# Attention inner loop: three-matmul scores for the short key ranges, transposes limited to live keys, and a matching reorder of the ScalarE and VectorE steps

A Trainium2 kernel in raw Bass, reviewed for correctness before it was run.

## The reference

~~~python
import numpy as np
import jax
import jax.numpy as jnp
def _softmax(x, axis=-1):
    return jax.nn.softmax(x, axis=axis)
def _gelu(x):
    return jax.nn.gelu(x, approximate=True)
def _silu(x):
    return jax.nn.silu(x)
def _sigmoid(x):
    return jax.nn.sigmoid(x)
def _layernorm(x, axis=-1, eps=1e-05):
    m = jnp.mean(x, axis=axis, keepdims=True)
    v = jnp.var(x, axis=axis, keepdims=True)
    return (x - m) / jnp.sqrt(v + eps)
def _scatter_add(tgt, idx, src, axis=0):
    return tgt.at[idx].add(src)
def _segment_sum(src, seg, n):
    return jax.ops.segment_sum(src, seg, n)
kernel_name = 'mk_macaron_d1_jaxref_r4_9efb2f'
def setup_inputs(seed: int=0):
    np.random.seed(seed)
    _w = jnp.asarray
    def _L0_attn_setup():
        import jax, jax.numpy as jnp
        import numpy as np
        B, S, H = (1, 512, 1024)
        NH = 32
        QK_NOPE, QK_ROPE, V_DIM = (128, 64, 128)
        Q_LORA, KV_LORA = (384, 128)
        EPS = 1e-06
        def _rms_norm(x, w):
            return x * jax.lax.rsqrt(jnp.mean(x * x, axis=-1, keepdims=True) + EPS) * w
        def _rope_cos_sin(seqlen, dim):
            freqs = 1.0 / 10000.0 ** (jnp.arange(0, dim, 2, dtype=jnp.float32) / dim)
            t = jnp.arange(seqlen, dtype=jnp.float32)
            ang = jnp.outer(t, freqs)
            return (jnp.cos(ang), jnp.sin(ang))
        def _apply_rope(x, cos, sin):
            x1 = x[..., 0::2]
            x2 = x[..., 1::2]
            r1 = x1 * cos - x2 * sin
            r2 = x1 * sin + x2 * cos
            return jnp.stack([r1, r2], axis=-1).reshape(x.shape)
        key = jax.random.key(seed)
        ks = jax.random.split(key, 7)
        s = 0.02
        return {'x': jax.random.normal(ks[0], (B, S, H), jnp.float32), 'wq_a': jax.random.normal(ks[1], (Q_LORA, H), jnp.float32) * s, 'q_norm_w': jnp.ones((Q_LORA,), jnp.float32), 'wq_b': jax.random.normal(ks[2], (NH * (QK_NOPE + QK_ROPE), Q_LORA), jnp.float32) * s, 'wkv_a': jax.random.normal(ks[3], (KV_LORA + QK_ROPE, H), jnp.float32) * s, 'kv_norm_w': jnp.ones((KV_LORA,), jnp.float32), 'wkv_b': jax.random.normal(ks[4], (NH * (QK_NOPE + V_DIM), KV_LORA), jnp.float32) * s, 'wo': jax.random.normal(ks[5], (H, NH * V_DIM), jnp.float32) * s}
    _L0_attn_in = _L0_attn_setup()
    def _L0_ffn_setup():
        import jax, jax.numpy as jnp
        import numpy as np
        B_, S, D = (4, 1024, 1024)
        E, R, O = (8, 16, 1024)
        TOP_K = 2
        SCALING = 8.0 / R
        key = jax.random.key(seed)
        ks = jax.random.split(key, 5)
        x = jax.random.normal(ks[0], (B_, S, D), dtype=jnp.float32)
        router_w = jax.random.normal(ks[1], (E, D), dtype=jnp.float32) * (1.0 / np.sqrt(D))
        router_b = jax.random.normal(ks[2], (E,), dtype=jnp.float32) * 0.01
        A = jax.random.normal(ks[3], (E, R, D), dtype=jnp.float32) * (1.0 / np.sqrt(D))
        Bm = jax.random.normal(ks[4], (E, O, R), dtype=jnp.float32) * 0.02
        return {'x': x, 'router_w': router_w, 'router_b': router_b, 'A': A, 'Bm': Bm}
    _L0_ffn_in = _L0_ffn_setup()
    _d = {'L0_attn_x': _L0_attn_in['x'], 'L0_attn_wq_a': _L0_attn_in['wq_a'], 'L0_attn_q_norm_w': _L0_attn_in['q_norm_w'], 'L0_attn_wq_b': _L0_attn_in['wq_b'], 'L0_attn_wkv_a': _L0_attn_in['wkv_a'], 'L0_attn_kv_norm_w': _L0_attn_in['kv_norm_w'], 'L0_attn_wkv_b': _L0_attn_in['wkv_b'], 'L0_attn_wo': _L0_attn_in['wo'], 'L0_ffn_router_w': _L0_ffn_in['router_w'], 'L0_ffn_router_b': _L0_ffn_in['router_b'], 'L0_ffn_A': _L0_ffn_in['A'], 'L0_ffn_Bm': _L0_ffn_in['Bm']}
    _x0 = _d['L0_attn_x']
    _d['L0_attn_x'] = jax.random.normal(jax.random.fold_in(jax.random.key(seed), 1), (4, 512, 1024), dtype=_x0.dtype)
    del _x0
    return _d
def reference(L0_attn_x, L0_attn_wq_a, L0_attn_q_norm_w, L0_attn_wq_b, L0_attn_wkv_a, L0_attn_kv_norm_w, L0_attn_wkv_b, L0_attn_wo, L0_ffn_router_w, L0_ffn_router_b, L0_ffn_A, L0_ffn_Bm):
    def _L0_attn_ref(x, wq_a, q_norm_w, wq_b, wkv_a, kv_norm_w, wkv_b, wo):
        import jax, jax.numpy as jnp
        import numpy as np
        B, S, H = (1, 512, 1024)
        NH = 32
        QK_NOPE, QK_ROPE, V_DIM = (128, 64, 128)
        Q_LORA, KV_LORA = (384, 128)
        EPS = 1e-06
        def _rms_norm(x, w):
            return x * jax.lax.rsqrt(jnp.mean(x * x, axis=-1, keepdims=True) + EPS) * w
        def _rope_cos_sin(seqlen, dim):
            freqs = 1.0 / 10000.0 ** (jnp.arange(0, dim, 2, dtype=jnp.float32) / dim)
            t = jnp.arange(seqlen, dtype=jnp.float32)
            ang = jnp.outer(t, freqs)
            return (jnp.cos(ang), jnp.sin(ang))
        def _apply_rope(x, cos, sin):
            x1 = x[..., 0::2]
            x2 = x[..., 1::2]
            r1 = x1 * cos - x2 * sin
            r2 = x1 * sin + x2 * cos
            return jnp.stack([r1, r2], axis=-1).reshape(x.shape)
        b, s, _ = x.shape
        cos, sin = _rope_cos_sin(s, QK_ROPE)
        q = _rms_norm(x @ wq_a.T, q_norm_w) @ wq_b.T
        q = q.reshape(b, s, NH, QK_NOPE + QK_ROPE)
        q_nope, q_pe = (q[..., :QK_NOPE], q[..., QK_NOPE:])
        q_pe = _apply_rope(q_pe, cos[None, :, None, :], sin[None, :, None, :])
        kv = x @ wkv_a.T
        kv_c, k_pe = (kv[..., :KV_LORA], kv[..., KV_LORA:])
        k_pe = _apply_rope(k_pe, cos[None, :, :], sin[None, :, :])
        kv_up = _rms_norm(kv_c, kv_norm_w) @ wkv_b.T
        kv_up = kv_up.reshape(b, s, NH, QK_NOPE + V_DIM)
        k_nope, v = (kv_up[..., :QK_NOPE], kv_up[..., QK_NOPE:])
        scale = 1.0 / jnp.sqrt(jnp.float32(QK_NOPE + QK_ROPE))
        scores = (jnp.einsum('bshd,bthd->bhst', q_nope, k_nope) + jnp.einsum('bshd,btd->bhst', q_pe, k_pe)) * scale
        causal = jnp.tril(jnp.ones((s, s), bool))
        scores = jnp.where(causal[None, None], scores, jnp.finfo(scores.dtype).min)
        probs = jax.nn.softmax(scores, axis=-1)
        out = jnp.einsum('bhst,bthd->bshd', probs, v).reshape(b, s, NH * V_DIM)
        return out @ wo.T
    def _L0_ffn_ref(x, router_w, router_b, A, Bm):
        import jax, jax.numpy as jnp
        import numpy as np
        B_, S, D = (4, 1024, 1024)
        E, R, O = (8, 16, 1024)
        TOP_K = 2
        SCALING = 8.0 / R
        flat = x.reshape(-1, x.shape[-1])
        N = flat.shape[0]
        logits = flat @ router_w.T + router_b
        probs = jax.nn.softmax(logits, axis=-1)
        topv, topi = jax.lax.top_k(probs, TOP_K)
        gates = topv / jnp.sum(topv, axis=-1, keepdims=True)
        w = jnp.zeros((N, E), dtype=flat.dtype).at[jnp.arange(N)[:, None], topi].add(gates)
        h = jnp.einsum('nd,erd->ner', flat, A)
        hw = h * w[:, :, None]
        out = jnp.einsum('ner,eor->no', hw, Bm) * SCALING
        return out.reshape(*x.shape[:-1], O)
    x = L0_attn_x
    x = x + 0.5 * _L0_ffn_ref(_layernorm(x, axis=-1), L0_ffn_router_w, L0_ffn_router_b, L0_ffn_A, L0_ffn_Bm)
    x = x + _L0_attn_ref(_layernorm(x, axis=-1), L0_attn_wq_a, L0_attn_q_norm_w, L0_attn_wq_b, L0_attn_wkv_a, L0_attn_kv_norm_w, L0_attn_wkv_b, L0_attn_wo)
    x = x + 0.5 * _L0_ffn_ref(_layernorm(x, axis=-1), L0_ffn_router_w, L0_ffn_router_b, L0_ffn_A, L0_ffn_Bm)
    return x
_drawn_inputs = setup_inputs
def setup_inputs(seed=0):
    import zlib
    import numpy as np
    out = dict(_drawn_inputs(seed))
    spreads = {'L0_attn_q_norm_w': (1.0, 0.6), 'L0_attn_kv_norm_w': (1.0, 0.6)}
    factors = {'L0_attn_wq_a': 8.0, 'L0_attn_wq_b': 8.0, 'L0_ffn_router_b': 8.0}
    for name, (base, spread) in spreads.items():
        noise = np.random.default_rng([zlib.crc32(name.encode()), seed]).standard_normal(out[name].shape)
        drawn = base * np.exp(spread * noise) if base else spread * noise
        out[name] = jnp.asarray(drawn.astype(out[name].dtype))
    for name, factor in factors.items():
        out[name] = (out[name] * factor).astype(out[name].dtype)
    return out
~~~

## The kernel before

This version passed the check below.

Parts that the change does not touch are left out, as marked.

~~~python
from contextlib import ExitStack
import concourse.bass as bass
from concourse import mybir
ALU = mybir.AluOpType
ACT = mybir.ActivationFunctionType
F32 = mybir.dt.float32
F32R = mybir.dt.float32r
AX_X = mybir.AxisListType.X
P = 128
MASKED = -1.0e30
LN_EPS = 1e-5
RMS_EPS = 1e-6
def build_macaron(nc, x, wzkv, qnorm, kvnorm, wqn, wpe, wk, wv, wo, ra, rb, bm,
                  c_ident, c_mask, c_tri, c_tok, c_pos, kept_out, kept_q, out):
    TOK, D = x.shape
    SEQ = c_pos.shape[2]
    NPAIR = TOK // SEQ // 2
    NT = 2 * SEQ // P
    HT = NT // 2
    PAIR = 2 * SEQ
    KD = D // P
    NH, _, QL = wqn.shape
    KQ = QL // P
    L = wk.shape[2]
    RO = c_tok.shape[2]
    ZK = QL + L + RO
    NG = NH // 2
    E = rb.shape[0]
    R = (ra.shape[1] - E) // E
    ER = E * R
    RA = E + ER
    NS = SEQ // P
    HALF = 512
    QSCALE = float((P + RO) ** -0.5)
    FFN_SCALE = 0.5 * 8.0 / R
    xt = x.rearrange("(t p) d -> t p d", p=P)
    outt = out.rearrange("(t p) d -> t p d", p=P)
    wzkv_k = wzkv.rearrange("(k p) n -> p k n", p=P)
    HQ = P // 2
    def keys_of(u, i):
        return max(P, HQ * (4 * u + i + 1))
    def blocks_of(u, i):
        return (4 * u + i) // 2 + 1
    def poff(u, i):
        return P * sum(blocks_of(u, n) for n in range(i))
    F0 = [0, NT, 3 * NT]
    NF = [NT, 2 * NT, NT]
    U0 = [0, 2 * NT, 5 * NT]
    LAT = [True, True, False]
    NPRE = 4
    def lat_pair(s):
# ... lines 52 to 63 left out
    with ExitStack() as ctx:
        def sb(name, shape, dt=F32):
            return ctx.enter_context(nc.sbuf_tensor(name, shape, dt))
        def sem(name):
            return ctx.enter_context(nc.semaphore(name))
        xacc = sb("xacc", [P, NT, D])
        zT = sb("zT", [P, 2, KQ, PAIR], F32R)
        keyT = sb("keyT", [P, 2, PAIR], F32R)
        ropeT = sb("ropeT", [P, 2, PAIR], F32R)
        lat = sb("lat", [P, 2, NT, L], F32R)
        ident = sb("ident", [P, P])
        mask = sb("mask", [P, P])
        tri = sb("tri", [P, E, E])
        tok_tab = sb("tok_tab", [P, NS, 2, RO])
        pos_tab = sb("pos_tab", [P, 2, SEQ])
        qn_bc = sb("qn_bc", [P, QL])
# ... lines 80 to 106 left out
        w_out = arena(0, 2, 2, D)
        pT = arena(4 * D, 2, NS, SEQ)
        w_pe = arena(W0, 2, QL)
        rope_r = arena(W0 + 2 * QL, 2, SEQ)
        w_q = arena(W0 + 2 * QL + 2 * SEQ, 2, 2, QL)
        A0 = W0 + 2 * QL + 2 * SEQ + 4 * QL
        assert A0 + 2 * SEQ == X0
        qT = [arena(A0, 2, PAIR), arena(X0 + 2 * PAIR, 2, PAIR)]
        qst = [arena(X0 + PAIR, PAIR), arena(8 * D, PAIR)]
        oT = arena(X0 + 4 * PAIR, 2, 2, 2, SEQ // 2)
        assert 8 * D + 2 * SEQ == W0
        S0 = 2 * ZK + 2 * L
        S1 = S0 + 3 * SEQ
        S2 = S1 + poff(0, NS) + poff(1, NS)
        stage = views("stage", S2 + 2 * RA + 2 * D, F32)
        NB = 3
# ... lines 123 to 137 left out
        rope_f = stage(S0, 3, SEQ)
        prob = [stage(S1, poff(0, NS)), stage(S1 + poff(0, NS), poff(1, NS))]
        s_wv = stage(S2, 2, L)
        s_wo = stage(S2 + 2 * L, 2, D)
        xpre = sb("xpre", [P, D])
        assert NB * ZK <= S1 - D and 2 * SEQ == D
        stats = sb("stats", [P, 2, 2, 6])
        mom = sb("mom", [P, NT, 4])
        mom_pre = sb("mom_pre", [P, NT, 4])
        lgt = sb("lgt", [P, 3, NT, E])
        rank = sb("rank", [P, NT, E])
        gsc = sb("gsc", [P, 3, NT])
        cmp = sb("cmp", [P, 2, HT, E, E])
        hw = sb("hw", [P, HT, ER])
        ssq = sb("ssq", [P, 2, 2])
        rms = sb("rms", [P, 2])
        rtmp = sb("rtmp", [P, 2, RO])
        negmax = sb("negmax", [P, 2, NS])
        rowsum = sb("rowsum", [P, 2, NS])
        rrec = sb("rrec", [P, 2, NS])
        def pre(t):
            return [xpre[:, :], pos_tab[:, :, :].rearrange("p a n -> p (a n)"), stage(S1 - D, D), s_bm][t]
        def x_of(s, i):
            src = source(s, i)
            return pre(src[1]) if isinstance(src, tuple) else xacc[:, src, :]
        ps = ctx.enter_context(nc.psum_tensor("ps", [P, 8, HALF], F32))
        ZH = ZK // 2
# ... lines 165 to 174 left out
        bt = ps[:, 7, :]
        def by_head(ap):
            return ap.rearrange("p (t h s) -> p h t s", h=2, s=HQ)
        def by_tile(ap):
            return ap.rearrange("p (t s) -> p t s", s=HQ)
        def bank_s(i):
            return ps[:, i % 2, :]
        def bank_t(i):
            return ps[:, 2 + i % 2, :]
        bank_pv = ps[:, 4, :]
        bank_q = ps[:, 5, :]
        def bank_y(j):
            return ps[:, 6 + j % 2, :]
        def bank_m(name, first):
            return bank_y({"m1": 0, "m3": 1}[name]) if first and name in ("m1", "m3") else bank_q
        ident_in = sem("ident_in")
        gate_in = sem("gate_in")
        consts_in = sem("consts_in")
        vec_const = sem("vec_const")
# ... lines 194 to 241 left out
        wq_kept = sem("wq_kept")
        wo_kept = sem("wo_kept")
        q_back = [sem(f"q_back{h}") for h in range(2)]
        o_back = [sem(f"o_back{n}") for n in range(2)]
        wo_in = sem("wo_in")
        wpe_hi = sem("wpe_hi")
        wpe_lo = sem("wpe_lo")
        scores_done = sem("scores_done")
        masked = sem("masked")
        max_ready = sem("max_ready")
        exp_done = sem("exp_done")
        rec_ready = sem("rec_ready")
        prob_ready = sem("prob_ready")
        pt_done = sem("pt_done")
        pt_hi = sem("pt_hi")
        pt_lo = sem("pt_lo")
        q_full = sem("q_full")
        q_act = sem("q_act")
        q_dve = sem("q_dve")
# ... lines 261 to 270 left out
        GATE_STEPS = 11
# ... lines 272 to 285 left out
        EARLY = list(reversed(range(NT)))
# ... lines 287 to 289 left out
        def first_lats(s, i):
            if not LAT[s]:
                return []
            return [{6: [0], 7: [1]}, {14: [0]}][s].get(i, [])
        def slot_n(p, g, k):
            return (p * NG + g) * 4 + k
        def settle(eng):
            eng.sem_inc(settled, 1)
        FILLS = [{
# ... lines 299 to 309 left out
        FIRST = [["pf1", "q2", "m1", "q3", "m3", "m0", "m2", "pe0", "w0", "w1", "q0", "q1"]] \
# ... lines 311 to 326 left out
        BEFORE = [["pe0", "w0", "w1", "q0", "q1", "pe1"]] + [["pe0", "q0", "q1", "pe1"]] * (NPAIR - 1)
        PRO = [counted(names, -len(names), 2 - len(names)) for names in BEFORE]
        FIRST_EV = [counted(names, 0, 0) for names in FIRST]
        PART = SEQ // 2
        EV = [len(q_events(p, False)) for p in range(NPAIR)]
        EVD = [n - 2 for n in EV]
# ... lines 333 to 375 left out
        def _(sp):
# ... lines 377 to 504 left out
            def stack_halves(r, b, used, c0=0, c1=SEQ):
                sp.wait_ge(rope_ready, r)
                settle(sp)
                if used is not None:
                    sp.wait_ge(scores_done, used)
                    settle(sp)
                for h in range(2):
# ... lines 512 to 532 left out
            def store(s, i):
                sp.wait_ge(ffn_added, F0[s] + i + 1)
                sp.dma_start(outt[(s - 1) * NT + i], xacc[:, target(s, i), :]).then_inc(stored[i], 16)
            sp.dma_start(ident[:, :], c_ident).then_inc(ident_in, 16)
            load_x(0, 0)
            load_ra()
# ... lines 539 to 554 left out
            sp.dma_start(kvn_bc[:, :], kvnorm.partition_broadcast(P)).then_inc(consts_in, 16)
            sp.dma_start(tok_tab[:, :, :, :], c_tok.rearrange("p (n r) w -> p n r w", n=NS)).then_inc(consts_in, 16)
            for h in range(2):
                own = slice(HQ * h, HQ * h + HQ)
                sp.dma_start(mask[own, 0:HQ], c_mask[own, own]).then_inc(consts_in, 16)
                sp.dma_start(mask[own, HQ:P], c_mask[0:HQ, HQ:P]).then_inc(consts_in, 16)
            sp.dma_start(pos_tab[:, :, :], c_pos).then_inc(consts_in, 16)
            for n in range(NB, KD):
# ... lines 563 to 600 left out
        def _(pe):
            def products(dst, passes, start=True, stop=True, skip=False):
                for n, (w, m) in enumerate(passes):
                    last = nc.tensor.matmul(dst, w, m, start=start and n == 0,
# ... lines 605 to 639 left out
            def ffn_down(f):
# ... lines 641 to 647 left out
                if before:
                    pe.wait_ge(ffn_added, before)
                t = f % HT
                hT = [hwT[:, part, t * P:(t + 1) * P] for part in range(2)]
# ... lines 652 to 679 left out
            def turn_latents(n):
# ... lines 681 to 684 left out
                for c in range(4):
                    nc.tensor.transpose(bt[:, c * P:(c + 1) * P], zck[:, c * P:(c + 1) * P], ident[:, :])
                nc.tensor.transpose(bkk(n), zck[:, 4 * P:5 * P], ident[:, :]).then_inc(zckt_done, 1)
            def ffn_step(s, i):
                f, u = F0[s] + i, U0[s] + i
# ... lines 690 to 845 left out
            def fill(p, g, name, ev):
# ... lines 847 to 874 left out
                elif name[0] == "m":
                    h, half = int(name[1]) % 2, int(name[1]) // 2
                    pe.wait_ge(wo_in, 32 * (g + 1))
                    nc.tensor.matmul(bank_m(name, ev is FIRST_EV[p]), s_wv[:, h, :],
                                     s_wo[:, h, half * HALF:(half + 1) * HALF],
                                     start=True, stop=True).then_inc(q_full, 1)
                else:
                    h = int(name[1])
                    pe.wait_ge(wq_in, 32 * (g + (1 if ev is PRO[p] else 2)))
                    for c in range(KQ):
                        last = nc.tensor.matmul(bank_q[:, c * P:(c + 1) * P], s_wqn[:, h, c * P:(c + 1) * P],
                                                s_wk[:, h, :], start=True, stop=True)
                    last.then_inc(q_full, 1)
            def scores(p, g, k, i, first, last):
                u, b = k % 2, k // 2
                n = slot_n(p, g, k)
                if i == 0 and u == 0:
                    a, d = q_slot(p, g, b, first, last)
# ... lines 893 to 895 left out
                if first and k == 3 and i == 0:
                    pe.wait_ge(qst_in, 64 * (turns(p, g, b) + 1))
                if not (first and k == 0 and i < 2):
                    pe.wait_ge(exp_done, 4 * n + i - 1)
                elif i == 0:
                    pe.wait_ge(xt_hi, U0[p] + NF[p] + NT)
                    pe.wait_ge(xt_lo, U0[p] + NF[p] + NT)
                qs = slice((4 * u + i) * P, (4 * u + i + 1) * P)
                ks = slice(b * SEQ, b * SEQ + keys_of(u, i))
                dst = bank_s(i)[:, 0:keys_of(u, i)]
                products(dst, three(qT[b][:, 0, qs], qT[b][:, 1, qs], keyT[:, 0, ks], keyT[:, 1, ks])
                         + [(qst[b][:, qs], ropeT[:, 0, ks]), (qst[b][:, qs], ropeT[:, 1, ks])])\
                    .then_inc(scores_done, 1)
            def turn_probs(n, k, i, first):
                u = k % 2
                pe.wait_ge(prob_ready, 4 * n + i + 1)
                if not (first and i < 2):
                    pe.wait_ge(pt_hi, 4 * n + i - 1)
                    pe.wait_ge(pt_lo, 4 * n + i - 1)
                for j in range(blocks_of(u, i)):
                    last = nc.tensor.transpose(bank_t(i)[:, j * P:(j + 1) * P],
                                               prob[u][:, poff(u, i) + j * P:poff(u, i) + (j + 1) * P], ident[:, :])
                last.then_inc(pt_done, 1)
            def values(n, k, first):
                u, b = k % 2, k // 2
                pe.wait_ge(pt_hi, 4 * n + 4)
                pe.wait_ge(pt_lo, 4 * n + 4)
                if not first:
                    pe.wait_ge(o_hi, n)
                    pe.wait_ge(o_lo, n)
                count = blocks_of(u, NS - 1)
                for j in range(count):
                    t = b * NS + j
                    s = slice(max(0, 2 * j - 4 * u) * P, SEQ)
                    last = products(bank_pv[:, s], three(lat[:, 0, t, :], lat[:, 1, t, :], pT[:, 0, j, s], pT[:, 1, j, s]),
                                    start=(j == 0), stop=(j == count - 1))
                last.then_inc(pv_done, 1)
            def output(p, g, k, j, first, last):
# ... lines 934 to 942 left out
                if j == 0:
                    pe.wait_ge(o_hi, slot_n(p, g, k) - 1)
                    pe.wait_ge(o_lo, slot_n(p, g, k) - 1)
                if not (first and k == 2 and j < 2):
                    pe.wait_ge(y_added, n - 1)
# ... lines 948 to 957 left out
            def slot(p, g, k, last=False):
                n, before = slot_n(p, g, k) - 1, (k - 1) % 4
                ev = q_events(p, last)
                scores(p, g, k, 0, False, last)
# ... lines 962 to 1021 left out
            def lat_steps(s):
                for j in range(NT - 1):
                    lat_step(s, j)
            def keep_clock(count, bank):
                for _ in range(count):
                    nc.tensor.matmul(bank[:, 0:P], ident[:, :], ident[:, :], start=True, stop=True)
# ... lines 1028 to 1052 left out
        def _(act):
            def hi(dst, src):
                return nc.scalar.activation(dst, src, ACT.Copy)
            def split_ra(n):
                act.wait_ge(ra_in, 16 * (n + 1))
                hi(w_ra[:, :, 0, :], s_ra).then_inc(ra_hi, 1)
            def split_bm(n):
                act.wait_ge(bm_in, 16 * (n + 1))
                hi(w_bm[:, 0], s_bm).then_inc(bm_hi, 1)
            def normalise(u, src, m):
                act.wait_ge(ln_rstd, u + 1)
# ... lines 1064 to 1072 left out
            def turned_x(u):
                act.wait_ge(xt_done, u + 1)
                hi(xnT[:, u % 2, 0, :], bx(u)).then_inc(xt_hi, 1)
            def turned_ffn(s, i):
                if i >= 2:
# ... lines 1078 to 1085 left out
            def keep_h(f):
                act.wait_ge(h_done, f + 1)
                if f >= 2:
                    act.wait_ge(h_added, f - 1)
                hi(h_parts[f % 2], bh).then_inc(h_read, 1)
            def lat_weights(n):
                buf = n % KD % NB
                before = len(range(buf, KD, NB)) * (n // KD) + n % KD // NB
                act.wait_ge(wl_in[buf], 16 * (before + 1))
                hi(w_lat[:, 0, n % KD, :], s_lat[:, buf, :]).then_inc(wl_hi, 1)
            def gates(c):
                act.wait_ge(gate_chain, c * GATE_STEPS + 3)
                ts = slice((c % 2) * HT, (c % 2 + 1) * HT)
                nc.scalar.activation(lgt[:, 1, ts], lgt[:, 0, ts], ACT.Exp).then_inc(gate_exp, 1)
            def turned_h(c):
                act.wait_ge(hwt_done, c + 1)
                if c:
                    act.wait_ge(ffn_done, HT * c)
                hi(hwT[:, 0, :], bhw).then_inc(hwt_hi, 1)
            def keep_latents(n):
                act.wait_ge(zk_half, n + 1)
# ... lines 1107 to 1110 left out
                for half in range(2):
                    if half:
                        act.wait_ge(zk_done, n + 1)
                    hi(zr[:, half * ZH:(half + 1) * ZH], bzs[half]).then_inc(z_read, 1)
            def squares(n):
                if n:
# ... lines 1117 to 1125 left out
            def latents(n):
                t = n % NT
                act.wait_ge(zckt_done, n + 1)
                ts = slice(t * P, (t + 1) * P)
                hi(lat[:, 0, t, :], zck[:, QL:QL + L]).then_inc(lat_hi, 1)
                hi(zT[:, 0, :, ts], bt[:, 0:QL].rearrange("p (k t) -> p k t", k=KQ)).then_inc(lat_hi, 1)
                hi(keyT[:, 0, ts], bt[:, QL:QL + P]).then_inc(lat_hi, 1)
                hi(ropeT[:, 0, ts], bkk(n)).then_inc(lat_hi, 1)
            def ffn_step(s, i):
                c = (F0[s] + i) // HT
# ... lines 1136 to 1184 left out
            def first_body(s):
                p = lat_pair(s)
                n = p * NT + NT - 1
                ev = q_events(p, False, True)
                def turn(k, i):
                    turned(slot_n(p, 0, k), k, i)
                def fills(*names):
                    for name in names:
                        if name in ev:
                            read_fill(p, 0, name, ev, True)
                keep_latents(n - 1)
                squares(n - 1)
                latents(n - 2)
                read_fill(p, 0, "q0", PRO[p])
                latents(n - 1)
                read_fill(p, 0, "q1", PRO[p])
                exps(p, 0, 0, 0)
                exps(p, 0, 0, 1)
                keep_latents(n)
                squares(n)
                exps(p, 0, 0, 2)
                exps(p, 0, 0, 3)
                read_fill(p, 0, "pe1", PRO[p])
                exps(p, 0, 1, 0)
                exps(p, 0, 1, 1)
                turn(0, 0)
                turn(0, 1)
                latents(n)
                turn(0, 2)
                turn(0, 3)
                fills("pf1")
                exps(p, 0, 1, 2)
                exps(p, 0, 1, 3)
                valued(slot_n(p, 0, 0), 0)
                fills("q2")
                turn(1, 0)
                turn(1, 1)
                fills("m1")
                turn(1, 2)
                turn(1, 3)
                fills("q3", "m3")
                if p > 0:
                    q_weights_back(1, 0)
                    q_weights_back(1, 1)
                valued(slot_n(p, 0, 1), 1)
                fills("m0")
                exps(p, 0, 2, 0)
                exps(p, 0, 2, 1)
                split_wpe(p, 1)
                exps(p, 0, 2, 2)
                fills("m2")
                exps(p, 0, 2, 3)
                if p > 0:
                    fills("pe0")
                turn(2, 0)
                turn(2, 1)
                if p == 0:
                    fills("pe0")
                turn(2, 2)
                turn(2, 3)
                fills("w0")
                exps(p, 0, 3, 0)
                exps(p, 0, 3, 1)
                fills("w1")
                valued(slot_n(p, 0, 2), 2)
                exps(p, 0, 3, 2)
                fills("q0")
                exps(p, 0, 3, 3)
                fills("q1")
            def q_weights_back(g, h):
                act.dma_start(w_q[:, h].bitcast(F32), kept_q[bass.ds(g, 1), :, h].rearrange("a p s n -> p (a s) n"))\
# ... lines 1256 to 1260 left out
            def read_fill(p, g, name, ev, first=False):
                a, d = ev[name]
                act.wait_ge(q_full, qbase(p, g) + a + 1)
                if name[0] == "q":
                    b, h = int(name[1]) // 2, int(name[1]) % 2
                    dst, src = by_head(qT[b][:, 0, :])[:, h], by_tile(bank_q)
                elif name[0] == "p":
                    if name == "pe0" and ev is not PRO[p]:
# ... lines 1269 to 1274 left out
                    h, half = int(name[1]) % 2, int(name[1]) // 2
                    if name in ("m0", "m2") and not first:
                        act.wait_ge(wo_kept, 16 * g)
                    dst, src = w_out[:, h, 0, half * HALF:(half + 1) * HALF], bank_m(name, first)
                else:
                    if name == "w0" and ev is not PRO[p]:
                        act.wait_ge(wq_kept, 16 * (g + 1))
                    dst, src = w_q[:, int(name[1]), 0, :], bank_q[:, 0:QL]
                hi(dst, src).then_inc(q_act, 1)
            def exps(p, g, k, i):
                n = slot_n(p, g, k)
                act.wait_ge(max_ready, 4 * n + i + 1)
                u = k % 2
                w = keys_of(u, i)
                nc.scalar.activation(prob[u][:, poff(u, i):poff(u, i) + w], bank_s(i)[:, 0:w], ACT.Exp,
                                     bias=negmax[:, k % 2, i:i + 1],
                                     accum_out=rowsum[:, k % 2, i:i + 1]).then_inc(exp_done, 1)
            def turned(n, k, i):
                count = blocks_of(k % 2, i)
                act.wait_ge(pt_done, 4 * n + i + 1)
                hi(pT[:, 0, 0:count, i * P:(i + 1) * P],
                   bank_t(i)[:, 0:count * P].rearrange("p (j s) -> p j s", s=P)).then_inc(pt_hi, 1)
            def valued(n, k):
                act.wait_ge(pv_done, n + 1)
                hi(oT[:, k % 2, 0].rearrange("p h (t s) -> p h t s", s=HQ), by_head(bank_pv)).then_inc(o_hi, 1)
            def split_wpe(p, g):
                act.wait_ge(wpe_in, 16 * (p * NG + g + 1))
                hi(w_pe[:, 0, :], s_wpe.rearrange("p k n -> p (k n)")).then_inc(wpe_hi, 1)
            def body(p, g, last=False):
                ev = q_events(p, last)
                def fills(k, place):
                    name = fill_at(p, place, k)
                    if name in ev:
                        read_fill(p, g, name, ev)
                for k in range(4):
                    n, before = slot_n(p, g, k) - 1, (k - 1) % 4
                    fills(k, "front")
                    exps(p, g, k, 0)
                    exps(p, g, k, 1)
                    turned(n, before, 0)
                    turned(n, before, 1)
                    fills(k, "output")
                    turned(n, before, 2)
                    exps(p, g, k, 2)
                    fills(k, "second")
                    if k == 1 and p > 0:
                        out_weights(p, g, 0)
                    turned(n, before, 3)
                    exps(p, g, k, 3)
                    fills(k, "first")
                    if k == 1 and not last:
                        split_wpe(p, g + 1)
                    fills(k, "third")
                    if k == 1 and p > 0 and not last:
                        q_weights_back(g + 1, 0)
                        q_weights_back(g + 1, 1)
                    valued(n, before)
                    fills(k, "values")
                    if k == 1 and p > 0:
                        out_weights(p, g, 1)
            def drained(p, s):
                n = all_slots(p) - 1
                for i in range(NS):
                    turned(n, 3, i)
                norm_ffn(s, 0)
                act.wait_ge(qst_in, 64 * (p + 1) * (2 * NG + 1))
# ... lines 1341 to 1381 left out
        def _(dve):
            def lo(dst, src, part):
                return nc.vector.tensor_tensor(dst, src, part.bitcast(F32), ALU.subtract)
            def split_ra(n):
                dve.wait_ge(ra_hi, n + 1)
                lo(w_ra[:, :, 1, :], s_ra, w_ra[:, :, 0, :]).then_inc(ra_lo, 1)
            def moments(n, xs, m, chain):
                st = stats[:, n % 2]
                for half in range(2):
                    nc.vector.bn_stats(st[:, half, :], xs[:, half * HALF:(half + 1) * HALF]).then_inc(chain, 1)
                dve.wait_ge(chain, 3 * n + 2)
                nc.vector.bn_aggr(m[:, 0:2], st).then_inc(chain, 1)
            def mom_ffn(s, i):
                if s == 0:
# ... lines 1396 to 1406 left out
            def turned_x(u):
                dve.wait_ge(xt_hi, u + 1)
                lo(xnT[:, u % 2, 1, :], bx(u), xnT[:, u % 2, 0, :]).then_inc(xt_lo, 1)
            def gates(c, stage_):
                first = (0, 3, 7, GATE_STEPS)
# ... lines 1412 to 1417 left out
                V = nc.vector
                ts = slice((c % 2) * HT, (c % 2 + 1) * HT)
                logit, ex, gate = (lgt[:, i, ts] for i in range(3))
                top, total, scale = (gsc[:, i, ts] for i in range(3))
                def per_tile(ap):
                    return ap.rearrange("p (t a) -> p t a", a=1).to_broadcast([P, HT, E])
                if stage_ == 0:
# ... lines 1425 to 1451 left out
            def turned_h(c):
                dve.wait_ge(hwt_hi, c + 1)
                lo(hwT[:, 1, :], bhw, hwT[:, 0, :]).then_inc(hwt_lo, 1)
            def ffn_add(s, i):
                if s == 2 and i == NF[s] - 1:
                    dve.wait_ge(half_done, 1)
                    xs = xacc[:, target(s, i), 0:HALF]
                    nc.vector.tensor_tensor(xs, bout(F0[s] + i)[:, 0], xs, ALU.add).then_inc(half_added, 1)
                dve.wait_ge(ffn_done, F0[s] + i + 1)
                if s == 1 and NT <= i < NT + NPRE:
# ... lines 1462 to 1464 left out
                if s == 2 and i == NF[s] - 1:
                    nc.vector.tensor_tensor(dst[:, 1], bout(F0[s] + i)[:, 1], xs[:, 1], ALU.add).then_inc(ffn_added, 1)
                    return
                nc.vector.tensor_tensor(dst, bout(F0[s] + i), xs, ALU.add).then_inc(ffn_added, 1)
            def tokens(n):
                t = n % NS
                V = nc.vector
# ... lines 1472 to 1474 left out
                H = RO // 2
# ... lines 1476 to 1488 left out
                V.tensor_tensor(zck[:, QL + L:ZK + RO].rearrange("p (a w) -> p a w", a=2),
                                twice[0], twice[1], ALU.add).then_inc(zck_ready, 1)
            def latents(n):
                t = n % NT
                ts = slice(t * P, (t + 1) * P)
                dve.wait_ge(lat_hi, 4 * n + 1)
                lo(lat[:, 1, t, :], zck[:, QL:QL + L], lat[:, 0, t, :]).then_inc(lat_lo, 1)
                dve.wait_ge(lat_hi, 4 * n + 3)
                lo(zT[:, 1, :, ts], bt[:, 0:QL].rearrange("p (k t) -> p k t", k=KQ), zT[:, 0, :, ts]).then_inc(lat_lo, 1)
                lo(keyT[:, 1, ts], bt[:, QL:QL + P], keyT[:, 0, ts]).then_inc(lat_lo, 1)
                dve.wait_ge(lat_hi, 4 * n + 4)
                lo(ropeT[:, 1, ts], bkk(n), ropeT[:, 0, ts]).then_inc(lat_lo, 1)
            def ffn_step(s, i):
                c = (F0[s] + i) // HT
# ... lines 1503 to 1534 left out
            def lat_step(s, j):
# ... lines 1536 to 1552 left out
                    mom_lat(s, j + 3)
                if s == 0 and j == 0:
                    dve.wait_ge(consts_in, 16 * 8)
                    nc.vector.tensor_scalar(qn_bc[:, :], qn_bc[:, :], QSCALE, None, ALU.mult).then_inc(vec_const, 1)
                    dve.wait_ge(vec_const, 1)
                if j == NT - 2 and p == 0:
                    read_fill(p, 0, "w0", PRO[p])
                    read_fill(p, 0, "w1", PRO[p])
                if j == NT - 2:
                    for u in range(2):
                        for i in range(NS):
                            a, b = poff(u, i) + keys_of(u, i), poff(u, i + 1)
                            if a < b:
                                nc.vector.memset(prob[u][:, a:b], 0.0)
            def first_body(s):
                p = lat_pair(s)
                n = p * NT + NT - 1
                ev = q_events(p, False, True)
                def maxi(k, i):
                    maxima(p, 0, k, i)
                def turn(k, i):
                    pt_split(slot_n(p, 0, k), k, i)
                def fills(*names):
                    for name in names:
# ... lines 1577 to 1600 left out
                maxi(1, 3)
                o_split(slot_n(p, 0, 0), 0)
                norms(p, 0, 1)
                turn(1, 0)
# ... lines 1605 to 1630 left out
                else:
# ... lines 1632 to 1643 left out
                    maxi(3, 1)
                o_split(slot_n(p, 0, 2), 2)
                adds(3, 0)
                maxi(3, 2)
# ... lines 1648 to 1654 left out
            def read_fill(p, g, name, ev):
# ... lines 1656 to 1659 left out
                if name[0] == "q":
                    b, h = int(name[1]) // 2, int(name[1]) % 2
                    high, low = (by_head(qT[b][:, part, :])[:, h] for part in range(2))
                    lo(low, by_tile(bank_q), high).then_inc(q_dve, 1)
                elif name[0] == "m":
                    h, s = int(name[1]) % 2, slice(int(name[1]) // 2 * HALF, (int(name[1]) // 2 + 1) * HALF)
                    lo(w_out[:, h, 1, s], bank_m(name, ev is FIRST_EV[p]), w_out[:, h, 0, s]).then_inc(q_dve, 1)
                else:
                    h = int(name[1])
                    lo(w_q[:, h, 1, :], bank_q[:, 0:QL], w_q[:, h, 0, :]).then_inc(q_dve, 1)
            def maxima(p, g, k, i):
                n, u = slot_n(p, g, k), k % 2
                dve.wait_ge(scores_done, 4 * n + i + 1)
                t = 4 * u + i
                diagonal, masks = (bank_s(i)[:, t * HQ:(t + 1) * HQ], mask[:, 0:HQ]) if t else \
                    (bank_s(i)[:, 0:P], mask[:, :])
                nc.vector.tensor_tensor(diagonal, diagonal, masks, ALU.add).then_inc(masked, 1)
                dve.wait_ge(masked, 4 * n + i + 1)
                nc.vector.tensor_reduce(negmax[:, u, i:i + 1], bank_s(i)[:, 0:keys_of(u, i)], AX_X, ALU.max,
                                        negate=True).then_inc(max_ready, 1)
            def norms(p, g, k):
                n, u = slot_n(p, g, k), k % 2
                dve.wait_ge(exp_done, 4 * n + NS)
                nc.vector.reciprocal(rrec[:, u, :], rowsum[:, u, :]).then_inc(rec_ready, 1)
                dve.wait_ge(rec_ready, n + 1)
                for i in range(NS):
                    pr = prob[u][:, poff(u, i):poff(u, i) + keys_of(u, i)]
                    nc.vector.tensor_scalar(pr, pr, rrec[:, u, i:i + 1], None, ALU.mult).then_inc(prob_ready, 1)
            def pt_split(n, k, i):
                count = blocks_of(k % 2, i)
                dve.wait_ge(pt_hi, 4 * n + i + 1)
                ap = [pT[:, part, 0:count, i * P:(i + 1) * P] for part in range(2)]
                lo(ap[1], bank_t(i)[:, 0:count * P].rearrange("p (j s) -> p j s", s=P), ap[0]).then_inc(pt_lo, 1)
            def y_add(p, g, k, j):
                b, tt, half = y_slot(k, j)
                dve.wait_ge(y_done, y_n(p, g, k) + j + 1)
                xs = xacc[:, slot_of(p, b * NS + tt), half * HALF:(half + 1) * HALF]
                nc.vector.tensor_tensor(xs, bank_y(j), xs, ALU.add).then_inc(y_added, 1)
            def o_split(n, k):
                dve.wait_ge(o_hi, n + 1)
                high, low = (oT[:, k % 2, part].rearrange("p h (t s) -> p h t s", s=HQ) for part in range(2))
                lo(low, by_head(bank_pv), high).then_inc(o_lo, 1)
            def slot(p, g, k, last=False, early=False):
                n, before = slot_n(p, g, k) - 1, (k - 1) % 4
                ev = q_events(p, last)
                def fills(place):
                    name = fill_at(p, place, k)
                    if name in ev:
                        read_fill(p, g, name, ev)
                maxima(p, g, k, 0)
                maxima(p, g, k, 1)
                fills("front")
                pt_split(n, before, 0)
                pt_split(n, before, 1)
                y_add(p, g, k, 0)
                fills("output")
                maxima(p, g, k, 2)
                pt_split(n, before, 2)
                y_add(p, g, k, 1)
                fills("second")
                maxima(p, g, k, 3)
                pt_split(n, before, 3)
                fills("first")
                if early:
# ... lines 1724 to 1726 left out
                fills("third")
                o_split(n, before)
                fills("values")
                y_add(p, g, k, 3)
# ... lines 1731 to 1807 left out
        def _(pool):
            G = nc.gpsimd
            def ln(u, moms, chain, count):
                def m(a):
                    return moms[:, a:a + 1]
                pool.wait_ge(chain, count)
                G.tensor_scalar_add(m(1), m(1), LN_EPS).then_inc(pool_chain, 1)
                pool.wait_ge(pool_chain, 3 * u + 1)
# ... lines 1816 to 1836 left out
            def add_h(f):
# ... lines 1838 to 1840 left out
                G.tensor_tensor(hb[:, f % NT, :], h_parts[f % 2][:, 0:RA], h_parts[f % 2][:, RA:2 * RA],
                                ALU.add).then_inc(h_added, 1)
            def rms_norm(n):
                pool.wait_ge(ssq_ready, 2 * n + 2)
# ... lines 1845 to 1887 left out
            def rotate(r, a_wait, first=False, between=None, c0=0, c1=SEQ):
# ... lines 1889 to 1908 left out
                link(G.tensor_tensor(both, both, swapped, ALU.add))
                G.tensor_tensor(low, both, high.bitcast(F32), ALU.subtract).then_inc(rope_ready, 1)
            def body(p, g, first=False, last=False):
                ev = q_events(p, last, first)
# ... lines 1913 to 1961 left out
def kernel(L0_attn_x, L0_attn_wq_a, L0_attn_q_norm_w, L0_attn_wq_b, L0_attn_wkv_a, L0_attn_kv_norm_w,
# ... lines 1963 to 1967 left out
    B, S, D = np.shape(L0_attn_x)
    QL = np.shape(L0_attn_wq_a)[0]
    L = np.shape(L0_attn_kv_norm_w)[0]
    RO = np.shape(L0_attn_wkv_a)[0] - L
    NOPE = 128
    NH = np.shape(L0_attn_wq_b)[0] // (NOPE + RO)
    E, R, _ = np.shape(L0_ffn_A)
# ... lines 1975 to 2007 left out
    for name, a in arrays.items():
        a = np.ascontiguousarray(a)
        feeds[f"in_{name}"] = a
        args.append(nc.dram_tensor(f"in_{name}", a.shape, mb.dt.from_np(a.dtype), kind="ExternalInput").ap())
    names = list(arrays)
    out = nc.dram_tensor("out_0", (B * S, D), mb.dt.float32, kind="ExternalOutput").ap()
    kept_out = nc.dram_tensor("kept_out", (NH // 2, 128, 2, 2, D), mb.dt.float32, kind="Internal").ap()
    kept_q = nc.dram_tensor("kept_q", (NH // 2, 128, 2, 2, QL), mb.dt.float32, kind="Internal").ap()
# ... lines 2016 to 2019 left out
~~~

## The change

Score tiles with at most 128 keys are built with three matmuls instead of five. The high and low key parts sit side by side as one moving operand, and the two halves of the bank are then added: ScalarE copies one half to SBUF and VectorE adds it back. The probability transposes move only the live keys. Even tiles are right-aligned in their PSUM bank, so the missing 64 key rows always fall on one corner that is zeroed once per pair, replacing the zero padding of `prob`. In even slots, transposed-tile work moves between the softmax steps to cover the extra hop.

~~~diff
--- before.py
+++ after.py
@@ -38,8 +38,14 @@
     wzkv_k = wzkv.rearrange("(k p) n -> p k n", p=P)
     HQ = P // 2
     def keys_of(u, i):
         return max(P, HQ * (4 * u + i + 1))
+    def few_keys(u, i):
+        return keys_of(u, i) <= P
+    def parts_n(p, g, k, i):
+        few = [sum(few_keys(u, n) for n in range(4)) for u in range(2)]
+        return (p * NG + g) * 2 * sum(few) + sum(few[n % 2] for n in range(k)) + \
+            sum(few_keys(k % 2, n) for n in range(i + 1))
     def blocks_of(u, i):
         return (4 * u + i) // 2 + 1
     def poff(u, i):
         return P * sum(blocks_of(u, n) for n in range(i))
@@ -147,8 +153,9 @@
         lgt = sb("lgt", [P, 3, NT, E])
         rank = sb("rank", [P, NT, E])
         gsc = sb("gsc", [P, 3, NT])
         cmp = sb("cmp", [P, 2, HT, E, E])
+        s_part = cmp[:, 0].rearrange("p (a t) e f -> p a (t e f)", a=2)
         hw = sb("hw", [P, HT, ER])
         ssq = sb("ssq", [P, 2, 2])
         rms = sb("rms", [P, 2])
         rtmp = sb("rtmp", [P, 2, RO])
@@ -180,8 +187,12 @@
         def bank_s(i):
             return ps[:, i % 2, :]
         def bank_t(i):
             return ps[:, 2 + i % 2, :]
+        def turned_at(u, i):
+            count = blocks_of(u, i)
+            c = 0 if i % 2 else NS - count
+            return bank_t(i)[:, c * P:(c + count) * P]
         bank_pv = ps[:, 4, :]
         bank_q = ps[:, 5, :]
         def bank_y(j):
             return ps[:, 6 + j % 2, :]
@@ -247,8 +258,10 @@
         wpe_hi = sem("wpe_hi")
         wpe_lo = sem("wpe_lo")
         scores_done = sem("scores_done")
         masked = sem("masked")
+        summed = sem("summed")
+        part_out = sem("part_out")
         max_ready = sem("max_ready")
         exp_done = sem("exp_done")
         rec_ready = sem("rec_ready")
         prob_ready = sem("prob_ready")
@@ -901,8 +914,17 @@
                     pe.wait_ge(xt_hi, U0[p] + NF[p] + NT)
                     pe.wait_ge(xt_lo, U0[p] + NF[p] + NT)
                 qs = slice((4 * u + i) * P, (4 * u + i + 1) * P)
                 ks = slice(b * SEQ, b * SEQ + keys_of(u, i))
+                if few_keys(u, i):
+                    both = bank_s(i)[:, 0:2 * keys_of(u, i)].rearrange("p (a s) -> p a s", a=2)
+                    nc.tensor.matmul(both, qT[b][:, 0, qs], keyT[:, :, ks], start=True, stop=False,
+                                     skip_group_check=True)
+                    nc.tensor.matmul(both[:, 0], qT[b][:, 1, qs], keyT[:, 0, ks], start=False, stop=False,
+                                     skip_group_check=True)
+                    nc.tensor.matmul(both, qst[b][:, qs], ropeT[:, :, ks], start=False, stop=True,
+                                     skip_group_check=True).then_inc(scores_done, 1)
+                    return
                 dst = bank_s(i)[:, 0:keys_of(u, i)]
                 products(dst, three(qT[b][:, 0, qs], qT[b][:, 1, qs], keyT[:, 0, ks], keyT[:, 1, ks])
                          + [(qst[b][:, qs], ropeT[:, 0, ks]), (qst[b][:, qs], ropeT[:, 1, ks])])\
                     .then_inc(scores_done, 1)
@@ -912,10 +934,11 @@
                 if not (first and i < 2):
                     pe.wait_ge(pt_hi, 4 * n + i - 1)
                     pe.wait_ge(pt_lo, 4 * n + i - 1)
                 for j in range(blocks_of(u, i)):
-                    last = nc.tensor.transpose(bank_t(i)[:, j * P:(j + 1) * P],
-                                               prob[u][:, poff(u, i) + j * P:poff(u, i) + (j + 1) * P], ident[:, :])
+                    w = min(P, keys_of(u, i) - j * P)
+                    last = nc.tensor.transpose(turned_at(u, i)[0:w, j * P:(j + 1) * P],
+                                               prob[u][:, poff(u, i) + j * P:poff(u, i) + j * P + w], ident[:, :])
                 last.then_inc(pt_done, 1)
             def values(n, k, first):
                 u, b = k % 2, k // 2
                 pe.wait_ge(pt_hi, 4 * n + 4)
@@ -1197,15 +1220,17 @@
                 latents(n - 2)
                 read_fill(p, 0, "q0", PRO[p])
                 latents(n - 1)
                 read_fill(p, 0, "q1", PRO[p])
+                apart(p, 0, 0)
                 exps(p, 0, 0, 0)
                 exps(p, 0, 0, 1)
                 keep_latents(n)
                 squares(n)
                 exps(p, 0, 0, 2)
                 exps(p, 0, 0, 3)
                 read_fill(p, 0, "pe1", PRO[p])
+                apart(p, 0, 1)
                 exps(p, 0, 1, 0)
                 exps(p, 0, 1, 1)
                 turn(0, 0)
                 turn(0, 1)
@@ -1227,8 +1252,9 @@
                     q_weights_back(1, 0)
                     q_weights_back(1, 1)
                 valued(slot_n(p, 0, 1), 1)
                 fills("m0")
+                apart(p, 0, 2)
                 exps(p, 0, 2, 0)
                 exps(p, 0, 2, 1)
                 split_wpe(p, 1)
                 exps(p, 0, 2, 2)
@@ -1242,8 +1268,9 @@
                     fills("pe0")
                 turn(2, 2)
                 turn(2, 3)
                 fills("w0")
+                apart(p, 0, 3)
                 exps(p, 0, 3, 0)
                 exps(p, 0, 3, 1)
                 fills("w1")
                 valued(slot_n(p, 0, 2), 2)
@@ -1280,8 +1307,14 @@
                     if name == "w0" and ev is not PRO[p]:
                         act.wait_ge(wq_kept, 16 * (g + 1))
                     dst, src = w_q[:, int(name[1]), 0, :], bank_q[:, 0:QL]
                 hi(dst, src).then_inc(q_act, 1)
+            def apart(p, g, k):
+                for i in range(NS):
+                    w = keys_of(k % 2, i)
+                    if few_keys(k % 2, i):
+                        act.wait_ge(scores_done, 4 * slot_n(p, g, k) + i + 1)
+                        hi(s_part[:, i, 0:w], bank_s(i)[:, w:2 * w]).then_inc(part_out, 1)
             def exps(p, g, k, i):
                 n = slot_n(p, g, k)
                 act.wait_ge(max_ready, 4 * n + i + 1)
                 u = k % 2
@@ -1292,9 +1325,9 @@
             def turned(n, k, i):
                 count = blocks_of(k % 2, i)
                 act.wait_ge(pt_done, 4 * n + i + 1)
                 hi(pT[:, 0, 0:count, i * P:(i + 1) * P],
-                   bank_t(i)[:, 0:count * P].rearrange("p (j s) -> p j s", s=P)).then_inc(pt_hi, 1)
+                   turned_at(k % 2, i).rearrange("p (j s) -> p j s", s=P)).then_inc(pt_hi, 1)
             def valued(n, k):
                 act.wait_ge(pv_done, n + 1)
                 hi(oT[:, k % 2, 0].rearrange("p h (t s) -> p h t s", s=HQ), by_head(bank_pv)).then_inc(o_hi, 1)
             def split_wpe(p, g):
@@ -1307,13 +1340,19 @@
                     if name in ev:
                         read_fill(p, g, name, ev)
                 for k in range(4):
                     n, before = slot_n(p, g, k) - 1, (k - 1) % 4
+                    apart(p, g, k)
                     fills(k, "front")
+                    if k % 2 == 0:
+                        turned(n, before, 0)
                     exps(p, g, k, 0)
-                    exps(p, g, k, 1)
-                    turned(n, before, 0)
+                    if k % 2:
+                        exps(p, g, k, 1)
+                        turned(n, before, 0)
                     turned(n, before, 1)
+                    if k % 2 == 0:
+                        exps(p, g, k, 1)
                     fills(k, "output")
                     turned(n, before, 2)
                     exps(p, g, k, 2)
                     fills(k, "second")
@@ -1558,13 +1597,9 @@
                 if j == NT - 2 and p == 0:
                     read_fill(p, 0, "w0", PRO[p])
                     read_fill(p, 0, "w1", PRO[p])
                 if j == NT - 2:
-                    for u in range(2):
-                        for i in range(NS):
-                            a, b = poff(u, i) + keys_of(u, i), poff(u, i + 1)
-                            if a < b:
-                                nc.vector.memset(prob[u][:, a:b], 0.0)
+                    nc.vector.memset(bank_t(0)[HQ:P, (NS - 1) * P:NS * P], 0.0)
             def first_body(s):
                 p = lat_pair(s)
                 n = p * NT + NT - 1
                 ev = q_events(p, False, True)
@@ -1668,10 +1703,17 @@
                     h = int(name[1])
                     lo(w_q[:, h, 1, :], bank_q[:, 0:QL], w_q[:, h, 0, :]).then_inc(q_dve, 1)
             def maxima(p, g, k, i):
                 n, u = slot_n(p, g, k), k % 2
-                dve.wait_ge(scores_done, 4 * n + i + 1)
                 t = 4 * u + i
+                if few_keys(u, i):
+                    w = keys_of(u, i)
+                    dve.wait_ge(part_out, parts_n(p, g, k, i))
+                    nc.vector.tensor_tensor(bank_s(i)[:, 0:w], bank_s(i)[:, 0:w], s_part[:, i, 0:w],
+                                            ALU.add).then_inc(summed, 1)
+                    dve.wait_ge(summed, parts_n(p, g, k, i))
+                else:
+                    dve.wait_ge(scores_done, 4 * n + i + 1)
                 diagonal, masks = (bank_s(i)[:, t * HQ:(t + 1) * HQ], mask[:, 0:HQ]) if t else \
                     (bank_s(i)[:, 0:P], mask[:, :])
                 nc.vector.tensor_tensor(diagonal, diagonal, masks, ALU.add).then_inc(masked, 1)
                 dve.wait_ge(masked, 4 * n + i + 1)
@@ -1688,9 +1730,9 @@
             def pt_split(n, k, i):
                 count = blocks_of(k % 2, i)
                 dve.wait_ge(pt_hi, 4 * n + i + 1)
                 ap = [pT[:, part, 0:count, i * P:(i + 1) * P] for part in range(2)]
-                lo(ap[1], bank_t(i)[:, 0:count * P].rearrange("p (j s) -> p j s", s=P), ap[0]).then_inc(pt_lo, 1)
+                lo(ap[1], turned_at(k % 2, i).rearrange("p (j s) -> p j s", s=P), ap[0]).then_inc(pt_lo, 1)
             def y_add(p, g, k, j):
                 b, tt, half = y_slot(k, j)
                 dve.wait_ge(y_done, y_n(p, g, k) + j + 1)
                 xs = xacc[:, slot_of(p, b * NS + tt), half * HALF:(half + 1) * HALF]
@@ -1706,12 +1748,15 @@
                     name = fill_at(p, place, k)
                     if name in ev:
                         read_fill(p, g, name, ev)
                 maxima(p, g, k, 0)
-                maxima(p, g, k, 1)
+                if k % 2:
+                    maxima(p, g, k, 1)
                 fills("front")
                 pt_split(n, before, 0)
                 pt_split(n, before, 1)
+                if k % 2 == 0:
+                    maxima(p, g, k, 1)
                 y_add(p, g, k, 0)
                 fills("output")
                 maxima(p, g, k, 2)
                 pt_split(n, before, 2)
~~~

## The check

The check is the build for the chip, then a run in the instruction-level simulator with its race detector on. The run must end, and the outputs must be finite and agree with the reference within bounds. The ways it can end:

A. it passes
B. a data race: two accesses to the same memory (SBUF, PSUM or DRAM) that nothing orders, a PSUM bank conflict among them
C. a semaphore race: a wait that different increments can meet, or an increment or clear that is not ordered with a wait and can change what the wait sees
D. deadlock or hang: instructions wait on each other for ever, whether the build finds the cycle, the simulator stops, or the run times out
E. NaN or inf turns up in an output or on the way
F. wrong values: finite, but they differ from the reference by more than the check allows
G. a read of memory that was never written or still holds another tile's data, or an access out of bounds
H. the build refuses the kernel: no space, an operand or instruction that the hardware rules do not allow, or a check of the builder such as low-precision accumulation
I. the chip stops the program with an error

## The review, before the run

Sizes: SEQ 512, NS 4, HQ 64, NG 16, NPAIR 2. `keys_of` gives 128, 128, 192, 256 for u=0 and 320, 384, 448, 512 for u=1. `few_keys` holds only for (0,0) and (0,1).

**Scores.** The first matmul writes 256 columns with `start=True`. The second adds q_lo·k_hi to `both[:, 0]`, and the third adds the rope product to both halves. Their sum is the same five products as before. The written bits are set on all 256 columns before anything accumulates. `scores_done` still rises once per tile.

**`part_out` and `summed`.** `parts_n` gives 4 per group: 1, 2 at k=0 and 3, 4 at k=2. `apart` increments in that order on ScalarE alone, and `summed` rises on VectorE alone. The largest value is 128.

**`bank_s`.** PE reaches ScalarE through `scores_done`, then VectorE through `part_out`. The exp follows `max_ready`, and PE returns through `exp_done, 4 * n + i - 1`. `apart` precedes that exp on ScalarE, so columns 128:256 have been read before reuse. VectorE touches the bank only after the copy, so the two engines do not collide. The in-place sum is waited on before the mask add.

**`s_part` over `cmp[:, 0]`.** 4·8·8 F32 split by a=2 gives [P, 2, 128], which fits exactly. Between k=0 and k=2, the next `apart` waits for scores that follow the earlier exps, hence the earlier sums. The gates that use `cmp` belong to the FFN phases. Their results feed the latents and so the scores, which orders them before the first copy. Later gates follow VectorE's own waits on `part_out`.

**Transposes.** Only even i leaves a 64-key tail: (0,2), (1,0), (1,2). Right-aligned, that last block always lies at columns 384:512 of bank 2. `turned` and `pt_split` read all 128 partitions there, so rows 64:128 must be zero. The memset sets them. The only later full-height write at those columns is (0,0). Its keys 64..127 are masked by `mask[own, HQ:P]`, so exp gives exact zero and the corner stays zero. A 64-row output covers whole quadrants, and the Trainium skill's PSUM page says `first_mm` clears bits, not data. Odd i has whole blocks. The unwritten `prob` tails are no longer read.

**Memset placement.** This deserves the least trust, because the bank map is not shown. The first scores wait for all `xt_hi`/`xt_lo`, which suggests banks 0–1 hold the transposed x. The last such tile is j=7. ScalarE's `first_body` has no `turned_x`, so that tile is consumed in `lat_step(6)` or earlier. The memset is the last statement of VectorE's `lat_step(6)`, after its own `turned_x` has waited on `xt_hi`. If the z halves sat in bank 2, their 288 columns would miss the corner but could collide with PE on the bank. Later PE writes to bank 2 follow `prob_ready`, the same kind of ordering the old memsets used. The memset repeats for the second pair.

**Deadlock, regular slot.** ScalarE waits for both scores at the slot's top. PE's `scores(k,1)` needs only the previous slot's last exp, already issued. VectorE then runs max 0, splits 0 and 1, max 1. ScalarE runs turned 0, exp 0, turned 1, exp 1. Split 1 needs turned 1, which needs exp 0, which needs max 0. Exp 1 needs max 1, which comes after split 1. There is no cycle. `scores(k,2)` needs exp 0, which is still early.

**Deadlock, `first_body`.** `apart(p, 0, 0)` follows the "q1" read that the scores need anyway. `apart(p, 0, 2)` sits after `valued` and "m0". VectorE's `maxi(2, 0)` would block only if it preceded the m3 split that PE's m0 fill may need. Scores at k=2 already require q3, and ScalarE reads q3 and m3 together, so this looks safe, though VectorE's lines are hidden.

**Build.** F32 memset of PSUM at partition 64, a 64-row transpose and two more semaphores all look legal. VectorE's sum has one PSUM input.

A 0.78, B 0.07, C 0.01, D 0.06, E 0.01, F 0.03, G 0.01, H 0.02, I 0.01

Forecast: A

## The result

The version passed the check. It also gave the right result on a Trainium2 chip.

## Which parts matter

Each of these was run through the same check:

- the change without its part at lines 1311 to 1674 (from `fills(k, "front")`) of the kernel before: failed with a data race ("PsumBankConflict: PSUM bank conflict (core 0): Activation READ(ps) and the earlier DVE WRITE(ps) both use PSUM bank 0, partitions 0-31, and nothing orders them: the earlier instruction is DVE instruction #178 and engine Activation is only synchronized with DVE instructions through #177. Two engines may not access one 2048-byte PSUM bank within the same 32-partition quadrant at the same time, reads included and whether or not their bytes overlap (here partitions 0-127 on DVE and 0-127 on Activation): the bank is one single-ported RAM per partition and the")

## Why

The version passed the check and gave the right result on a Trainium2 chip. One other run is shown. Leaving out the part of the change from `fills(k, "front")` at line 1311 through line 1674 ended in a `PsumBankConflict` on bank 0 between an "Activation READ(ps)" and an earlier "DVE WRITE(ps)". That run decides the score bank; the rest is read from the code.

**Score bank.** PE now leaves two partial scores side by side. ScalarE copies the right half with `hi(s_part[:, i, 0:w], bank_s(i)[:, w:2 * w]).then_inc(part_out, 1)`. VectorE then writes the left half of the same bank, first with the sum and then with the mask. The columns are disjoint, but the bank and quadrants are shared, so the copy must finish first.

The new `maxima` ensures it with `dve.wait_ge(part_out, parts_n(p, g, k, i))`. The left-out part contains this change. Without it, `maxima` waits only on `scores_done`, which is also what `apart` waits on, while the `apart` calls of `first_body`, outside the range, remain. The mask add and the copy then run unordered. With the sum left out too, the mask add is the only VectorE write to bank 0 that remains among the printed lines, and the message fits it. The instruction itself cannot be counted out.

**Counts.** With SEQ 512, `few_keys` is true only for (0,0) and (0,1). `parts_n` gives 1 and 2 at k=0, 3 and 4 at k=2, and adds 4 per group, up to 128. `apart` increments in that order on one engine. A `parts_n` value one too low would let VectorE pass before the copy, and one too high could stall it. Not run.

**Bank reuse.** `apart` precedes the exp of its tile on ScalarE, and, except for the first two tiles of a pair, PE waits `exp_done, 4 * n + i - 1` before refilling the bank. That wait therefore covers the copy as well as the exp.

**Paired reorder.** In an even slot VectorE's order is maxima 0, split 0, split 1, maxima 1. ScalarE's is turned 0, exp 0, turned 1, exp 1. Split 1 waits for turned 1, which stands after exp 0, which needs maxima 0, so these waits close no cycle.

With ScalarE's former order (exp 0, exp 1, turned 0, turned 1) against the new VectorE order, exp 1 would wait for maxima 1. On VectorE, maxima 1 stands after split 1, and split 1 waits for turned 1, which stands after exp 1 on ScalarE. That is a cycle. No run shows it alone; the left-out run stopped at the conflict.

**Zeroed corner.** The transposes with a 64-key tail are (0,2), (1,0) and (1,2), all in bank 2. Right-aligned, their last block always lies at columns 384:512. `nc.vector.memset(bank_t(0)[HQ:P, (NS - 1) * P:NS * P], 0.0)` fills rows 64:128 there. The full-height block of (0,0) rewrites those rows with the probabilities of masked keys, which are zero. Left alignment would have moved the tail from tile to tile and put stale rows into `pT`. Not run.

**Not settled.** The order of the memset against earlier users of bank 2 lies partly in lines left out; the passing run shows only that no conflict was found. The left-out run bundles the ScalarE reorder, the memset and the sum, so it does not show each to be needed separately.

## On a chip

The race detector asks whether two accesses to a PSUM bank are ordered, but a simulator pass is not a run on the chip's own timing; by the Trainium skill's PSUM page a collision there ends the run with status 1004 and can give wrong data. The stated chip result speaks against a collision in the run made, since the version gave the right result on a Trainium2 chip. Nothing shown covers repeated runs.

## The review in hindsight

The forecast was right. The step that decided it is the trace of the score bank: "VectorE touches the bank only after the copy, so the two engines do not collide." The left-out run failed on bank 0 between these two engines, which is the collision that this ordering prevents. The review backed it with the `parts_n` values and with the fact that `apart` precedes the exp.

The alignment argument for the zeroed corner was worked out with real key counts and agrees with the result. The trace of the even slot also covered both engines and found no cycle.

One gap is real though harmless. The review checked the new orders on ScalarE and VectorE together but did not say that they depend on each other. ScalarE's former order against the new VectorE order would close a cycle through `max_ready` and `pt_hi`, as both printed orders show.

It gave its least trust to the memset's place, which rested on a bank map in lines left out. No run shown tests that place by itself.

## What to carry to other kernels

When a change gives a second engine a read of a PSUM bank, check that every other engine's access to that bank and quadrant, reads included, is ordered with that read, even where the columns are disjoint. A shared wait on the producer (here `scores_done`) does not order the two consumers: the run with the `maxima` change among the parts left out failed with a bank conflict, while the full version, where `maxima` waits on `part_out`, passed. The Trainium skill's PSUM page gives the rule: guard by bank and quadrant, not by address.
